# Gated sigmoid cross-attention followed by a top-4 mixture-of-experts layer

A Trainium2 kernel in Tile, and a series of changes to it. Each change is traced through the code, then its result is given.

A loop over the batches normalizes `x`, forms sigmoid attention against `kv`, adds it to `x`, writes the normalized rows to `t_rows` and the residual base to `out`, and picks four experts per token. `place` turns the choices into slots of the DRAM `table`, and two busy experts found by `choose` are started early through `look`, `turn_early`, `hidden_early` and `output_early`. The remaining work is cut into chunks of up to four 128-row blocks; `chunk` gathers rows, runs the expert's first matrix product and the later blocks of its second at one of several sizes in a `tc.Switch`, with blocks 0 and 1 of the second after it, and adds the gated rows into `out` with accumulating DMAs. PSUM is split into four tiles in `ps_h`, two slots in `ps_y` and two in `ps_t`, and expert weights turn through three places in `w1r`, `w2r` and `br`. Tile's recorded dependencies order engines and DMAs, while manual schedules keep the chosen engines in the order of the code.

## The inputs

The reference program's inputs, by name, type and shape:

~~~text
x: float32 [8, 256, 512]
ctx_2048: float32 [8, 256, 512]
g_xattn: float32 [1]
g_ffn: float32 [1]
L0_ffn_norm_w: float32 [512]
L0_ffn_gate_w: float32 [16, 512]
L0_ffn_gate_b: float32 [16]
L0_ffn_w1: float32 [16, 1024, 512]
L0_ffn_b1: float32 [16, 1024]
L0_ffn_w2: float32 [16, 512, 512]
L0_ffn_b2: float32 [16, 512]
~~~

## The kernel

This version passes the check below.

~~~python
from contextlib import ExitStack
import concourse.bass as bass
import concourse.tile as tile
from concourse import mybir
from concourse.bass import ts
from concourse.masks import make_identity
from concourse._compat import with_exitstack
F32 = mybir.dt.float32
I32 = mybir.dt.int32
U32 = mybir.dt.uint32
AF = mybir.ActivationFunctionType
ALU = mybir.AluOpType
AX = mybir.AxisListType
PSUM = bass.MemoryType.PSUM
P = 128
ALPHA = 1.702
LIMIT = 7.0
EPS = 1e-5
TOP_K = 4
SLOTS = 3
CHOOSE = 3
SEEN = (5, 6)
AHEAD = 3
@with_exitstack
def kernel_body(
    ctx: ExitStack,
    tc: tile.TileContext,
    x: bass.AP,
    kv: bass.AP,
    g_xattn: bass.AP,
    g_ffn: bass.AP,
    norm_w: bass.AP,
    gate_w: bass.AP,
    gate_b: bass.AP,
    w1: bass.AP,
    b1: bass.AP,
    w2: bass.AP,
    b2: bass.AP,
    out: bass.AP,
):
    nc = tc.nc
    ET = mybir.EngineType
    B, D, N = x.shape
    E, _, HC, _, I = w1.shape
    H = N
    IC = I // P
    DC = D // P
    NCH = N // P
    NT = B * DC
    T = NT * P
    K = TOP_K
    R = 4
    J = T // (R * P)
    SURE = E
    MAXC = (T * K + E * (R * P - 1)) // (R * P)
    assert MAXC * R < P
    GRAIN = 16
    SIZES = list(range(2 * P, R * P + 1, GRAIN))
    HALF = P // 2
    ROWS = E * NT
    out_rows = out.rearrange("b d n -> (b d) n")
    out_halves = out.rearrange("b d (g n) -> (b d g) n", g=2)
    const = ctx.enter_context(tc.tile_pool(name="const", bufs=1))
    ring = ctx.enter_context(tc.tile_pool(name="ring", bufs=1))
    one = ctx.enter_context(tc.tile_pool(name="one", bufs=1))
    ps_h = ctx.enter_context(tc.tile_pool(name="ps_h", bufs=4, space=PSUM))
    ps_y = ctx.enter_context(tc.tile_pool(name="ps_y", bufs=2, space=PSUM))
    ps_t = ctx.enter_context(tc.tile_pool(name="ps_t", bufs=2, space=PSUM))
    t_rows = tc.dram_tile([T, H], F32, name="t_rows")
    table = tc.dram_tile([ROWS * P, 2], F32, name="table")
    w1r = ring.tile([P, SLOTS, HC, 2, I], F32, name="w1r")
    w2r = ring.tile([P, SLOTS, IC, H], F32, name="w2r")
    br = ring.tile([P, SLOTS, H], F32, name="br")
    bh = ring.tile([P, 2, 2, IC], F32, name="bh")
    moe = ctx.enter_context(tc.tile_pool(name="moe", bufs=1))
    turns_of = {
        "xg": (moe, [P, H], R),
        "xT": (moe, [P, HC, R * P], 1),
        "act": (moe, [P, IC, R * P], 1),
        "ga": (moe, [P, R * P], 2),
        "v": (moe, [P, R * P], 2),
        "y": (moe, [P, H], R),
        "yh": (moe, [P, H // 2], 1),
    }
    held_tiles = {
        tag: [pool.tile(shape, F32, name=f"{tag}{i}") for i in range(n)]
        for tag, (pool, shape, n) in turns_of.items()
    }
    def buf(tag, b):
        tiles = held_tiles[tag]
        return tiles[b % len(tiles)]
    gx_raw = const.tile([P, 1], F32, name="gx_raw")
    gf_raw = const.tile([P, 1], F32, name="gf_raw")
    nw = const.tile([P, HC], F32, name="nw")
    Q = P // HC
    gw = const.tile([P, HC, Q], F32, name="gw")
    nc.vector.memset(gw, 0.0)
    b1s = const.tile([P, E, 2, IC], F32, name="b1s")
    gbc = const.tile([P, 1], F32, name="gbc")
    nc.vector.memset(gbc, 0.0)
    ident = const.tile([P, P], F32, name="ident")
    make_identity(nc, ident)
    ones = const.tile([P, P], F32, name="ones")
    nc.gpsimd.memset(ones, 1.0)
    blank = ones.bitcast(mybir.dt.bfloat16)[:, 0:P]
    ahead = const.tile([P, P], F32, name="ahead")
    nc.gpsimd.affine_select(
        out=ahead,
        in_=ones,
        pattern=[[1, P]],
        compare_op=ALU.is_gt,
        fill=0.0,
        base=0,
        channel_multiplier=-1,
    )
    behind = const.tile([P, 1], F32, name="behind")
    nc.gpsimd.memset(behind[0:HALF], 2.0 * T)
    nc.gpsimd.memset(behind[HALF:P], 2.0 * T + 1.0)
    eps = const.tile([P, 1], F32, name="eps")
    nc.gpsimd.memset(eps, EPS)
    eps2 = const.tile([P, 1], F32, name="eps2")
    nc.gpsimd.memset(eps2, EPS * EPS)
    fold = const.tile([P, E], F32, name="fold")
    nc.vector.tensor_reduce(
        fold, ident.rearrange("p (k q) -> p q k", k=HC)[:, 0:E], AX.X, ALU.add
    )
    upto = const.tile([P, P], F32, name="upto")
    nc.gpsimd.iota(
        upto, [[1, P]], base=0, channel_multiplier=0,
        allow_small_or_imprecise_dtypes=True,
    )
    tok = const.tile([P, NT], F32, name="tok")
    nc.gpsimd.iota(
        tok, [[P, NT]], base=0, channel_multiplier=1,
        allow_small_or_imprecise_dtypes=True,
    )
    steps = const.tile([P, NT - 1], F32, name="steps")
    nc.gpsimd.iota(
        steps, [[P, NT - 1]], base=P, channel_multiplier=0,
        allow_small_or_imprecise_dtypes=True,
    )
    firsts = const.tile([P, J], F32, name="firsts")
    nc.gpsimd.iota(
        firsts, [[R, J]], base=0, channel_multiplier=0,
        allow_small_or_imprecise_dtypes=True,
    )
    grains = const.tile([P, len(SIZES) - 1], F32, name="grains")
    nc.gpsimd.iota(
        grains, [[GRAIN, len(SIZES) - 1]], base=SIZES[0], channel_multiplier=0,
        allow_small_or_imprecise_dtypes=True,
    )
    unit = const.tile([P, MAXC + 1], F32, name="unit")
    nc.gpsimd.iota(
        unit, [[1, MAXC + 1]], base=0, channel_multiplier=0,
        allow_small_or_imprecise_dtypes=True,
    )
    marks = const.tile([P, P // R - 1], F32, name="marks")
    nc.gpsimd.iota(
        marks, [[R, P // R - 1]], base=R, channel_multiplier=0,
        allow_small_or_imprecise_dtypes=True,
    )
    part = const.tile([P, 1], F32, name="part")
    nc.gpsimd.iota(
        part, [[0, 1]], base=0, channel_multiplier=1,
        allow_small_or_imprecise_dtypes=True,
    )
    upper = const.tile([P, E, E], F32, name="upper")
    nc.gpsimd.memset(upper, 1.0)
    nc.gpsimd.affine_select(
        out=upper,
        in_=upper,
        pattern=[[1, E], [-1, E]],
        compare_op=ALU.is_ge,
        fill=0.0,
        base=0,
        channel_multiplier=0,
    )
    ebase = const.tile([P, E], F32, name="ebase")
    nc.gpsimd.iota(
        ebase, [[T, E]], base=0, channel_multiplier=0,
        allow_small_or_imprecise_dtypes=True,
    )
    for tag in ("xT", "act", "yh"):
        nc.gpsimd.memset(buf(tag, 0), 0.0)
    for h in range(2):
        nc.gpsimd.dma_start(
            out=table.rearrange("(h p r) c -> h p (r c)", h=2, p=P)[h],
            in_=buf("xT", 0).rearrange("p c n -> p (c n)")[:, 0:ROWS],
        )
    gx = const.tile([P, 1], F32, name="gx")
    gf = const.tile([P, 1], F32, name="gf")
    taken = [
        const.tile([P, DC, E], F32, name=f"taken{b}") for b in range(B + 1)
    ]
    nc.gpsimd.memset(taken[0], 0.0)
    def operands():
        nc.sync.dma_start(out=nw, in_=norm_w)
        nc.sync.dma_start(out=gw[:, :, 0:E], in_=gate_w)
        nc.sync.dma_start(out=b1s, in_=b1)
        nc.sync.dma_start(out=gbc[0:E], in_=gate_b.unsqueeze(1))
    def settle():
        nc.scalar.activation(gx, gx_raw, AF.Tanh)
        nc.scalar.activation(gf, gf_raw, AF.Tanh)
        nc.vector.tensor_scalar(
            b1s[:, :, 1, :], b1s[:, :, 1, :], 1.0, None, ALU.add
        )
        nc.vector.tensor_scalar(marks, marks, part, None, ALU.is_le)
        nc.vector.tensor_reduce(unit[:, MAXC : MAXC + 1], marks, AX.X, ALU.add)
        nc.vector.scalar_tensor_tensor(
            part, unit[:, MAXC : MAXC + 1], -float(R), part, ALU.mult, ALU.add
        )
    def place_of(c):
        return (c + 2) % SLOTS
    def load_hidden(e, c, part=None, **kw):
        some = slice(0, HC) if part is None else part
        nc.sync.dma_start(
            out=w1r[:, place_of(c), some],
            in_=w1[bass.ds(e, 1), :, some].rearrange("o p c s i -> p (o c) s i"),
            **kw,
        )
    def load_output(e, c, **kw):
        nc.sync.dma_start(
            out=w2r[:, place_of(c)],
            in_=w2[bass.ds(e, 1)].rearrange("o p c h -> p (o c) h"),
            **kw,
        )
        nc.sync.dma_start(
            out=br[:, place_of(c)],
            in_=b2[bass.ds(e, 1)].rearrange("o h -> (o h)").partition_broadcast(P),
            **kw,
        )
    def small(name, *shape, dtype=F32):
        return one.tile(list(shape), dtype, name=name)
    done = small("done", P, E)
    rough = [small(f"rough{i}", P, (MAXC + 1) * E) for i in range(2)]
    def turn(k, px, lo):
        xg = buf("xg", k)
        for h in range(HC):
            nc.tensor.transpose(px[:, h, :], xg[:, ts(h, P)], ident)
        nc.vector.tensor_tensor(
            buf("xT", 0)[:, :, lo : lo + P],
            px,
            nw.unsqueeze(2).to_broadcast([P, HC, P]),
            ALU.mult,
        )
    def hidden(slot, bias, i, lo, n):
        xT, act = buf("xT", 0), buf("act", 0)
        halves = []
        for h in range(2):
            ph = buf("h", 2 * i + h)
            for k in range(HC):
                nc.tensor.matmul(
                    ph[:, 0:n],
                    w1r[:, slot, k, h, ts(i, P)],
                    xT[:, k, lo : lo + n],
                    start=(k == 0),
                    stop=(k == HC - 1),
                )
            halves.append(ph)
        ga, v = buf("ga", i), buf("v", i)
        nc.vector.tensor_scalar(
            ga[:, 0:n],
            halves[0][:, 0:n],
            bias[:, 0, i : i + 1],
            LIMIT,
            ALU.add,
            ALU.min,
        )
        nc.scalar.activation(ga[:, 0:n], ga[:, 0:n], AF.Gelu_apprx_sigmoid)
        nc.vector.tensor_scalar(
            v[:, 0:n],
            halves[1][:, 0:n],
            bias[:, 1, i : i + 1],
            1.0 + LIMIT,
            ALU.add,
            ALU.min,
        )
        nc.vector.scalar_tensor_tensor(
            act[:, i, lo : lo + n], v[:, 0:n], 1.0 - LIMIT, ga[:, 0:n], ALU.max, ALU.mult
        )
    def combine(slot, py, y, lo, gate):
        act = buf("act", 0)
        for i in range(IC):
            nc.tensor.matmul(
                py,
                act[:, i, lo : lo + P],
                w2r[:, slot, i, :],
                start=(i == 0),
                stop=(i == IC - 1),
            )
        nc.vector.tensor_tensor(y, py, br[:, slot, :], ALU.add)
        nc.scalar.activation(y, y, AF.Copy, scale=gate)
    def combine_half(slot, py, y, lo, gate):
        act = buf("act", 0)
        for i in range(IC):
            for g in range(2):
                nc.tensor.matmul(
                    py[ts(g, HALF), 0 : H // 2],
                    act[:, i, lo : lo + HALF],
                    w2r[:, slot, i, ts(g, H // 2)],
                    start=(i == 0),
                    stop=(i == IC - 1),
                )
        for g in range(2):
            nc.vector.tensor_tensor(
                y[ts(g, HALF)],
                py[ts(g, HALF), 0 : H // 2],
                br[ts(g, HALF), slot, ts(g, H // 2)],
                ALU.add,
            )
        nc.scalar.activation(y, y, AF.Copy, scale=gate)
    def deliver(c, y, ids, rows=out_rows):
        put = nc.gpsimd.indirect_dma_start(
            out=rows,
            out_offset=bass.IndirectOffsetOnAxis(ap=ids, axis=0),
            in_=y,
            in_offset=None,
            compute_op=ALU.add,
            bounds_check=rows.shape[0] - 1,
            oob_is_err=False,
        )
        for other in added.setdefault(c, []):
            tc.declare_no_dep(put.ins, other.ins, reason="a row is once in a chunk")
        added[c].append(put)
    added = {}
    inorder = ctx.enter_context(ExitStack())
    inorder.enter_context(
        tc.manual_schedule(engines={ET.PE, ET.DVE, ET.Activation, ET.SP})
    )
    with tc.tile_pool(name="att", bufs=2) as ap:
        xs, kvs = {}, {}
        def load(b):
            xs[b] = ap.tile([P, DC, N], F32, tag="x", name=f"xs{b}", bufs=5)
            for c in range(DC):
                nc.sync.dma_start(out=xs[b][:, c, :], in_=x[b, ts(c, P), :])
        def load_context(b, engine=nc.sync):
            kvs[b] = ap.tile([P, DC, N], F32, tag="kv", name=f"kv{b}")
            for c in range(DC):
                engine.dma_start(out=kvs[b][:, c, :], in_=kv[b, ts(c, P), :])
        mvs = {}
        def stats(b, c, kind):
            if c == 0:
                mvs[kind, b] = ap.tile(
                    [P, DC, 2], F32, tag=f"mv{kind}", name=f"mv{kind}_{b}", bufs=3
                )
            st = ap.tile([P, 6], F32, tag="st", name=f"st{kind}_{b}_{c}", bufs=3)
            nc.vector.bn_stats(st, xs[b][:, c, :])
            nc.vector.bn_aggr(mvs[kind, b][:, c, :], st)
        sds, qs = {}, {}
        def first_root(b):
            sds[b] = ap.tile([P, DC], F32, tag="sd1", name=f"sd1_{b}")
            nc.scalar.activation(sds[b], mvs[1, b][:, :, 1], AF.Sqrt, bias=eps)
        def first_norm(b):
            mv = mvs.pop((1, b))
            rs = ap.tile([P, DC], F32, tag="rs1", name=f"rs1_{b}")
            nc.vector.reciprocal(rs, sds.pop(b))
            qs[b] = ap.tile([P, DC, N], F32, tag="q", name=f"q{b}", bufs=1)
            for c in range(DC):
                nc.vector.tensor_scalar(
                    qs[b][:, c, :],
                    xs[b][:, c, :],
                    mv[:, c, 0:1],
                    rs[:, c : c + 1],
                    ALU.subtract,
                    ALU.mult,
                )
        kvTs, scs = {}, {}
        def flip_context(b):
            kvTs[b] = ap.tile([P, NCH, D], F32, tag="kvT", name=f"kvT{b}")
            for n0 in range(0, NCH, 2):
                pt = ps_t.tile([P, 2, D], F32, tag="t", name=f"pkv{b}_{n0}")
                for k in range(2):
                    for c in range(DC):
                        nc.tensor.transpose(
                            pt[:, k, ts(c, P)], kvs[b][:, c, ts(n0 + k, P)], ident
                        )
                nc.scalar.copy(kvTs[b][:, n0 : n0 + 2, :], pt)
        def scores(b, n):
            if n == 0:
                scs[b] = ap.tile([P, NCH, N], F32, tag="sc", name=f"sc{b}")
            ps = ps_h.tile([P, N], F32, tag="h", name=f"psc{b}_{n}")
            for c in range(DC):
                nc.tensor.matmul(
                    ps,
                    qs[b][:, c, ts(n, P)],
                    kvs[b][:, c, :],
                    start=(c == 0),
                    stop=(c == DC - 1),
                )
            nc.scalar.activation(scs[b][:, n, :], ps, AF.Sigmoid, scale=D**-0.5)
        def attend(b, c):
            po = ps_y.tile([P, N], F32, tag="y", name=f"pav{b}_{c}")
            for n in range(NCH):
                nc.tensor.matmul(
                    po,
                    kvTs[b][:, n, ts(c, P)],
                    scs[b][:, n, :],
                    start=(n == 0),
                    stop=(n == NCH - 1),
                )
            nc.vector.scalar_tensor_tensor(
                xs[b][:, c, :], po, gx, xs[b][:, c, :], ALU.mult, ALU.add
            )
            stats(b, c, 2)
        us, norms = {}, {}
        def second_norm(b):
            mv = mvs.pop((2, b))
            sd = ap.tile([P, 2, DC], F32, tag="sd2", name=f"sd2_{b}")
            nc.scalar.activation(sd[:, 0, :], mv[:, :, 1], AF.Sqrt, bias=eps)
            nc.scalar.activation(
                sd[:, 1, :], mv[:, :, 1], AF.Sqrt, bias=eps2, scale=1.0 + EPS
            )
            rs = ap.tile([P, 2, DC], F32, tag="rs2", name=f"rs2_{b}")
            nc.vector.reciprocal(rs, sd)
            mr = ap.tile([P, 2, DC], F32, tag="mr", name=f"mr_{b}")
            nc.vector.scalar_tensor_tensor(
                mr,
                mv[:, :, 0].unsqueeze(1).to_broadcast([P, 2, DC]),
                -1.0,
                rs,
                ALU.mult,
                ALU.mult,
            )
            us[b] = [
                ap.tile([P, H], F32, tag="u", name=f"u{b}_{c}")
                if b % 2 == 0
                else buf("y", c)
                for c in range(DC)
            ]
            for c in range(DC):
                nc.scalar.activation(
                    us[b][c],
                    xs[b][:, c, :],
                    AF.Identity,
                    bias=mr[:, 1, c : c + 1],
                    scale=rs[:, 1, c : c + 1],
                )
                nc.sync.dma_start(
                    out=t_rows[ts(b * DC + c, P), :], in_=us[b][c]
                )
            norms[b] = ap.tile([P, 2, DC], F32, tag="ss", name=f"ss{b}")
            nc.vector.tensor_scalar(
                norms[b][:, 0, :], rs[:, 0, :], gf, 1.0, ALU.mult, ALU.add
            )
            nc.vector.tensor_scalar(norms[b][:, 1, :], mr[:, 0, :], gf, None, ALU.mult)
        def base(b):
            ss = norms.pop(b)
            for c in range(DC):
                nc.scalar.activation(
                    xs[b][:, c, :],
                    xs[b][:, c, :],
                    AF.Identity,
                    bias=ss[:, 1, c : c + 1],
                    scale=ss[:, 0, c : c + 1],
                )
                nc.sync.dma_start(
                    out=out_rows[ts(b * DC + c, P), :], in_=xs[b][:, c, :]
                )
        tTs, lTs = {}, {}
        def flip_rows(b):
            tTs[b] = ap.tile([P, HC, D], F32, tag="tT", name=f"tT{b}", bufs=1)
            for c in range(DC):
                pt = ps_t.tile([P, HC, P], F32, tag="t", name=f"ptT{b}_{c}")
                for k in range(HC):
                    nc.tensor.transpose(pt[:, k, :], us[b][c][:, ts(k, P)], ident)
                nc.vector.tensor_tensor(
                    tTs[b][:, :, ts(c, P)],
                    pt,
                    nw.unsqueeze(2).to_broadcast([P, HC, P]),
                    ALU.mult,
                )
        def logits(b):
            tT = tTs.pop(b)
            pl = ps_y.tile([P, D], F32, tag="y", name=f"pl{b}")
            for k in range(HC):
                nc.tensor.matmul(
                    pl[ts(k, Q)], gw[:, k, :], tT[:, k, :], start=True, stop=True
                )
            lTs[b] = ap.tile([P, D], F32, tag="lT", name=f"lT{b}", bufs=1)
            nc.vector.tensor_scalar(lTs[b], pl, gbc, None, ALU.add)
        picks = {}
        def pick(b):
            lT = lTs.pop(b)
            plt = ps_t.tile([P, DC, E], F32, tag="t", name=f"plt{b}")
            for c in range(DC):
                nc.tensor.matmul(
                    plt[:, c, :], lT[:, ts(c, P)], fold, start=True, stop=True
                )
            lg = ap.tile([P, DC, E], F32, tag="lg", name=f"lg{b}")
            nc.vector.tensor_copy(lg, plt)
            top = ap.tile([P, DC, 8], F32, tag="top", name=f"top{b}")
            idx = ap.tile([P, DC, 8], U32, tag="idx", name=f"idx{b}")
            for c in range(DC):
                nc.vector.max(top[:, c, :], lg[:, c, :])
            ex = ap.tile([P, DC, K], F32, tag="ex", name=f"ex{b}")
            nc.vector.tensor_tensor(
                ex,
                top[:, :, 0:K],
                top[:, :, 0:1].to_broadcast([P, DC, K]),
                ALU.subtract,
            )
            for c in range(DC):
                nc.vector.max_index(idx[:, c, :], top[:, c, :], lg[:, c, :])
            idf = ap.tile([P, DC, K], F32, tag="idf", name=f"idf{b}")
            nc.vector.tensor_copy(idf, idx[:, :, 0:K])
            sel = ap.tile([P, DC, K, E], F32, tag="sel", name=f"sel{b}")
            nc.vector.tensor_tensor(
                sel,
                upto[:, 0:E].unsqueeze(1).unsqueeze(1).to_broadcast([P, DC, K, E]),
                idf.unsqueeze(3).to_broadcast([P, DC, K, E]),
                ALU.is_equal,
            )
            mask = ap.tile([P, DC, E], F32, tag="mask", name=f"mask{b}")
            nc.vector.tensor_reduce(
                mask, sel.rearrange("p c k e -> p c e k"), AX.X, ALU.add
            )
            nc.vector.tensor_tensor(
                taken[b][:, 1, :], taken[b][:, 0, :], mask[:, 0, :], ALU.add
            )
            nc.vector.tensor_tensor(
                taken[b + 1][:, 0, :], taken[b][:, 1, :], mask[:, 1, :], ALU.add
            )
            picks[b] = ex, sel, mask
        def powers(b):
            ex, _, _ = picks[b]
            nc.scalar.activation(ex, ex, AF.Exp)
        def place(b):
            ex, sel, mask = picks.pop(b)
            pp = ps_y.tile([P, DC + 1, E], F32, tag="y", name=f"pp{b}")
            nc.tensor.matmul(pp[:, 0:DC], ahead, mask, start=True, stop=False)
            nc.tensor.matmul(pp[:, 0:DC], ones, taken[b], start=False, stop=True)
            nc.tensor.matmul(
                pp[:, DC], ones, taken[b + 1][:, 0, :], start=True, stop=True
            )
            sm = ap.tile([P, DC], F32, tag="sm", name=f"sm{b}")
            nc.vector.tensor_reduce(sm, ex, AX.X, ALU.add)
            nc.vector.reciprocal(sm, sm)
            pair = ap.tile([P, DC, K, 2], F32, tag="pair", name=f"pair{b}", bufs=B)
            nc.vector.scalar_tensor_tensor(
                pair[:, :, :, 1],
                ex,
                gf,
                sm.unsqueeze(2).to_broadcast([P, DC, K]),
                ALU.mult,
                ALU.mult,
            )
            nc.vector.tensor_copy(
                pair[:, :, :, 0],
                tok[:, ts(b, DC)].unsqueeze(2).to_broadcast([P, DC, K]),
            )
            pe = ap.tile([P, DC, E], F32, tag="pe", name=f"pe{b}")
            nc.vector.tensor_tensor(
                pe, pp[:, 0:DC], ebase.unsqueeze(1).to_broadcast([P, DC, E]), ALU.add
            )
            ws = ap.tile([P, DC, K, E], F32, tag="ws", name=f"ws{b}")
            nc.vector.tensor_tensor(
                ws, sel, pe.unsqueeze(2).to_broadcast([P, DC, K, E]), ALU.mult
            )
            slot = ap.tile([P, DC * K], F32, tag="slot", name=f"slot{b}")
            nc.vector.tensor_reduce(
                slot, ws.rearrange("p c k e -> p (c k) e"), AX.X, ALU.add
            )
            sloti = ap.tile([P, DC * K], I32, tag="sloti", name=f"sloti{b}", bufs=B)
            nc.vector.tensor_copy(sloti, slot)
            for c in range(DC):
                for k in range(K):
                    j = c * K + k
                    put = nc.gpsimd.indirect_dma_start(
                        out=table,
                        out_offset=bass.IndirectOffsetOnAxis(
                            ap=sloti[:, j : j + 1], axis=0
                        ),
                        in_=pair[:, c, k, :],
                        in_offset=None,
                    )
                    for other in puts:
                        tc.declare_no_dep(
                            put.ins, other.ins, reason="each slot is written once"
                        )
                    puts.append(put)
            if b < B - 1 and b >= CHOOSE - 1:
                counts = ap.tile([P, E], F32, tag="counts", name=f"counts{b}")
                nc.vector.tensor_copy(counts, pp[:, DC])
                return counts
            return pp[:, DC]
        puts = []
        early = {}
        chosen = small("chosen", P, 8, dtype=U32)
        picks_of = small("picks_of", P, len(SEEN), E)
        def choose(pcnt):
            key = small("key", P, E)
            nc.vector.scalar_tensor_tensor(
                key, pcnt, float(E), upto[:, 0:E], ALU.mult, ALU.subtract
            )
            most = small("most", P, 8)
            nc.vector.max(most, key)
            nc.vector.max_index(chosen, most, key)
            number = small("number", P, len(SEEN))
            nc.vector.tensor_copy(number, chosen[:, 0 : len(SEEN)])
            nc.vector.tensor_tensor(
                picks_of,
                upto[:, 0:E].unsqueeze(1).to_broadcast([P, len(SEEN), E]),
                number.unsqueeze(2).to_broadcast([P, len(SEEN), E]),
                ALU.is_equal,
            )
        def number_of(a, engine):
            return nc.values_load(
                chosen[0:1, a : a + 1],
                engines=[engine],
                min_val=0,
                max_val=E - 1,
                skip_runtime_bounds_check_because="an index of E numbers",
            )
        def load_early(a):
            e = number_of(a, ET.SP)
            return [
                lambda: load_hidden(e, a - 2, slice(0, HC // 2)),
                lambda: load_hidden(e, a - 2, slice(HC // 2, HC)),
                lambda: load_output(e, a - 2),
            ]
        def look(a, pcnt):
            mine = small(f"mine{a}", P, E)
            nc.vector.tensor_tensor(mine, pcnt, picks_of[:, a], ALU.mult)
            rows = small(f"rows{a}", P, 1)
            nc.vector.tensor_reduce(rows, mine, AX.X, ALU.add)
            there = small(f"there{a}", P, AHEAD)
            nc.vector.tensor_scalar(there, steps[:, 0:AHEAD], rows, None, ALU.is_le)
            blocks = small(f"blocks{a}", P, 1)
            nc.vector.tensor_reduce(blocks, there, AX.X, ALU.add)
            if a == 0:
                nc.vector.tensor_scalar(done, picks_of[:, a], blocks, None, ALU.mult)
            else:
                nc.vector.scalar_tensor_tensor(
                    done, picks_of[:, a], blocks, done, ALU.mult, ALU.add
                )
            e = number_of(a, ET.Pool)
            pairs = small(f"pairs{a}", P, AHEAD, 2)
            nc.gpsimd.dma_start(
                out=pairs,
                in_=table.rearrange("(e k p) c -> e p k c", e=E, p=P)[
                    bass.ds(e, 1), :, 0:AHEAD
                ].rearrange("o p k c -> p (o k) c"),
            )
            early[a] = there, pairs
        def fetch_early(a):
            there, pairs = early[a]
            source = small(f"source{a}", P, AHEAD, dtype=I32)
            nc.vector.tensor_tensor(source, pairs[:, :, 0], there, ALU.mult)
            ids = small(f"eids{a}", P, AHEAD)
            nc.vector.scalar_tensor_tensor(
                ids, pairs[:, :, 0], -float(T), there, ALU.add, ALU.mult
            )
            target = small(f"target{a}", P, AHEAD, dtype=I32)
            nc.vector.tensor_scalar(target, ids, float(T), None, ALU.add)
            early[a] = pairs, target
            for k in range(AHEAD):
                nc.gpsimd.indirect_dma_start(
                    out=buf("xg", AHEAD * a + k),
                    out_offset=None,
                    in_=t_rows[0 : SEEN[a] * D, :],
                    in_offset=bass.IndirectOffsetOnAxis(ap=source[:, k : k + 1], axis=0),
                )
            e = number_of(a, ET.DVE)
            nc.vector.tensor_copy(
                bh[:, a], b1s[:, bass.ds(e, 1)].rearrange("p o s c -> p (o s) c")
            )
        def turn_early(a):
            for k in range(AHEAD):
                if k < 2:
                    px = ps_t.tile([P, HC, P], F32, tag="t", name=f"pte{a}_{k}")
                else:
                    px = buf("h", 3).rearrange("p (c n) -> p c n", c=HC)
                turn(AHEAD * a + k, px, k * P)
        def hidden_early(a, i):
            hidden(place_of(a - 2), bh[:, a], i, 0, AHEAD * P)
        def output_early(a):
            pairs, target = early[a]
            ys = []
            for k in range(AHEAD):
                ys.append(buf("y", AHEAD * a + k))
                combine(place_of(a - 2), buf("h", k), ys[k], k * P, pairs[:, k, 1:2])
            early[a] = ys, target
        def deliver_early(a, k):
            ys, target = early[a]
            deliver(f"ahead{a}", ys[k], target[:, k : k + 1])
        pieces = {
            1: lambda: load_hidden(0, 0, slice(0, HC // 2)),
            2: lambda: load_hidden(0, 0, slice(HC // 2, HC)),
            3: lambda: load_output(0, 0),
        }
        load_context(0, nc.scalar)
        nc.scalar.activation(gx, eps, AF.Sqrt)
        load(0)
        nc.sync.dma_start(out=gx_raw, in_=g_xattn.partition_broadcast(P))
        nc.sync.dma_start(out=gf_raw, in_=g_ffn.partition_broadcast(P))
        load(1)
        load_context(1)
        operands()
        for c in range(DC):
            stats(0, c, 1)
        first_root(0)
        first_norm(0)
        settle()
        flip_context(0)
        for b in range(B):
            if b + 2 < B:
                load(b + 2)
            for n in range(NCH - 1):
                scores(b, n)
            if b + 1 < B:
                for c in range(DC):
                    stats(b + 1, c, 1)
            if b > 1:
                flip_rows(b - 2)
            scores(b, NCH - 1)
            if b > 1:
                base(b - 2)
            if b + 2 < B:
                load_context(b + 2)
            if b in pieces:
                pieces[b]()
            if b > 1:
                logits(b - 2)
            if b + 1 < B:
                first_root(b + 1)
                first_norm(b + 1)
            if b > 0:
                attend(b - 1, 0)
            if b > 1:
                pick(b - 2)
                powers(b - 2)
            if b > 0:
                attend(b - 1, 1)
            if b + 1 < B:
                flip_context(b + 1)
            if b == SEEN[0] + 2:
                fetch_early(0)
            if b > 1:
                so_far = place(b - 2)
            if b > 0:
                second_norm(b - 1)
            if b == CHOOSE + 1:
                choose(so_far)
                waiting = load_early(0) + load_early(1)
            if b > CHOOSE:
                for piece in waiting[0 : 1 if len(waiting) > 4 else 0]:
                    piece()
                    waiting = waiting[1:]
            for a in range(len(SEEN)):
                if b == SEEN[a] + 1:
                    look(a, so_far)
        held_tiles["h"] = [
            ps_h.tile([P, R * P], F32, tag="h", name=f"ph{i}") for i in range(4)
        ]
        b = B - 1
        attend(b, 0)
        attend(b, 1)
        flip_rows(b - 1)
        turn_early(0)
        logits(b - 1)
        second_norm(b)
        for piece in waiting:
            piece()
        fetch_early(1)
        hidden_early(0, 0)
        pick(b - 1)
        base(b - 1)
        powers(b - 1)
        hidden_early(0, 1)
        place(b - 1)
        flip_rows(b)
        hidden_early(0, 2)
        logits(b)
        pick(b)
        base(b)
        powers(b)
        hidden_early(0, 3)
        pcnt = place(b)
        turn_early(1)
    cnt = small("cnt", P, 2, E)
    nc.vector.tensor_copy(cnt[:, 0], pcnt)
    nc.vector.scalar_tensor_tensor(
        cnt[:, 0], done, -float(P), cnt[:, 0], ALU.mult, ALU.add
    )
    first = small("first", P, E)
    nc.vector.scalar_tensor_tensor(
        first, ebase, 1.0 / P, done, ALU.mult, ALU.add
    )
    over = rough[0][:, 0 : E * (NT - 1)].rearrange("p (e j) -> p e j", e=E)
    nc.vector.tensor_tensor(
        over,
        cnt[:, 0].unsqueeze(2).to_broadcast([P, E, NT - 1]),
        steps.unsqueeze(1).to_broadcast([P, E, NT - 1]),
        ALU.is_gt,
    )
    nc.vector.tensor_reduce(cnt[:, 1], over, AX.X, ALU.add)
    nc.vector.tensor_scalar(cnt[:, 1], cnt[:, 1], 1.0, None, ALU.add)
    many = small("many", P, E, J)
    nc.vector.tensor_tensor(
        many,
        cnt[:, 1].unsqueeze(2).to_broadcast([P, E, J]),
        firsts.unsqueeze(1).to_broadcast([P, E, J]),
        ALU.is_gt,
    )
    units = small("units", P, E)
    nc.vector.tensor_reduce(units, many, AX.X, ALU.add)
    run = rough[0][:, 0 : E * E].rearrange("p (e j) -> p e j", e=E)
    nc.vector.tensor_tensor(
        run, upper, units.unsqueeze(1).to_broadcast([P, E, E]), ALU.mult
    )
    ends = small("ends", P, E)
    nc.vector.tensor_reduce(ends, run, AX.X, ALU.add)
    C1 = MAXC + 1
    past = rough[1].rearrange("p (c e) -> p c e", e=E)
    nc.vector.tensor_tensor(
        past,
        ends.unsqueeze(1).to_broadcast([P, C1, E]),
        unit.unsqueeze(2).to_broadcast([P, C1, E]),
        ALU.is_le,
    )
    expert = small("expert", P, C1)
    nc.vector.tensor_reduce(expert, past, AX.X, ALU.add)
    nc.vector.tensor_scalar(expert, expert, float(E - 1), None, ALU.min)
    nc.vector.tensor_tensor(
        past, past, units.unsqueeze(1).to_broadcast([P, C1, E]), ALU.mult
    )
    begin = small("begin", P, C1)
    nc.vector.tensor_reduce(begin, past, AX.X, ALU.add)
    nc.vector.tensor_tensor(begin, unit, begin, ALU.subtract)
    nc.vector.tensor_scalar(begin, begin, float(R), None, ALU.mult)
    nc.vector.tensor_tensor(
        past,
        expert.unsqueeze(2).to_broadcast([P, C1, E]),
        upto[:, 0:E].unsqueeze(1).to_broadcast([P, C1, E]),
        ALU.is_equal,
    )
    output_early(0)
    whole = small("whole", P, 2, C1)
    picked = rough[0].rearrange("p (c e) -> p c e", e=E)
    for h in range(2):
        nc.vector.tensor_tensor(
            picked, past, cnt[:, h].unsqueeze(1).to_broadcast([P, C1, E]), ALU.mult
        )
        nc.vector.tensor_reduce(whole[:, h], picked, AX.X, ALU.add)
    nb = whole[:, 1]
    last = small("last", P, C1)
    nc.vector.tensor_scalar(last, nb, 1.0 - R, 0.0, ALU.add, ALU.max)
    close = small("close", P, C1)
    nc.vector.tensor_scalar(close, begin, float(R), None, ALU.add)
    ending = small("ending", P, C1)
    nc.vector.tensor_tensor(ending, close, nb, ALU.is_ge)
    nc.vector.tensor_tensor(close, close, last, ALU.min)
    nc.vector.tensor_tensor(begin, begin, last, ALU.min)
    gap = small("gap", P, C1)
    nc.vector.tensor_tensor(gap, nb, close, ALU.subtract)
    nc.vector.tensor_tensor(gap, ending, gap, ALU.mult)
    nc.vector.tensor_tensor(close, close, gap, ALU.add)
    blocks = small("blocks", P, C1)
    nc.vector.tensor_tensor(blocks, close, begin, ALU.subtract)
    rows = small("rows", P, C1)
    nc.vector.scalar_tensor_tensor(
        rows, begin, -float(P), whole[:, 0], ALU.mult, ALU.add
    )
    nc.vector.scalar_tensor_tensor(rows, blocks, float(P), rows, ALU.mult, ALU.min)
    mine = slice(MAXC, C1)
    at = small("at", P, 1)
    nc.vector.tensor_tensor(first, first, past[:, MAXC, :], ALU.mult)
    nc.vector.tensor_reduce(at, first, AX.X, ALU.add)
    nc.vector.tensor_tensor(at, at, begin[:, mine], ALU.add)
    ati = small("ati", P, 1, dtype=I32)
    nc.vector.tensor_scalar(ati, at, part, float(ROWS - 1), ALU.add, ALU.min)
    got = small("got", P, P, 2)
    nc.gpsimd.indirect_dma_start(
        out=got.rearrange("p s c -> p (s c)"),
        out_offset=None,
        in_=table.rearrange("(r s) c -> r (s c)", s=P),
        in_offset=bass.IndirectOffsetOnAxis(ap=ati, axis=0),
    )
    lim = small("lim", P, 1)
    nc.vector.scalar_tensor_tensor(
        lim, part, -float(P), rows[:, mine], ALU.mult, ALU.add
    )
    half = small("half", P, 1)
    nc.vector.tensor_scalar(half, lim, float(HALF), None, ALU.is_le)
    late = small("late", P, 1)
    nc.vector.tensor_scalar(late, part, 2.0, None, ALU.is_ge)
    nc.vector.tensor_tensor(half, half, late, ALU.mult)
    full = small("full", P, P)
    nc.vector.tensor_scalar(full, upto, lim, None, ALU.is_lt)
    hidden_early(1, 0)
    hidden_early(1, 1)
    ids = small("ids", P, P)
    nc.vector.scalar_tensor_tensor(
        ids, got[:, :, 0], -float(T), full, ALU.add, ALU.mult
    )
    gts = small("gts", P, P)
    nc.vector.tensor_tensor(gts, got[:, :, 1], full, ALU.mult)
    twice = got.rearrange("p s c -> p (s c)").rearrange("p (c s) -> p c s", c=2)
    pid = ps_t.tile([P, 4, P], F32, tag="t", name="pid")
    nc.tensor.transpose(pid[:, 0, :], ids, ident)
    nc.tensor.transpose(pid[:, 1, :], gts, ident)
    idsG = small("idsG", P, P, dtype=I32)
    nc.vector.tensor_scalar(
        idsG, pid[:, 0, :], float(T), float(T - 1), ALU.add, ALU.min
    )
    gtsT = small("gtsT", P, P)
    nc.vector.tensor_copy(gtsT, pid[:, 1, :])
    for h, some in enumerate((ids, gts)):
        nc.vector.tensor_scalar(
            twice[:, h].rearrange("p (g s) -> p g s", g=2),
            some[:, 0:HALF].unsqueeze(1).to_broadcast([P, 2, HALF]),
            half,
            None,
            ALU.mult,
        )
        nc.tensor.transpose(pid[:, 2 + h, :], twice[:, h], ident)
    two = small("two", P, P)
    nc.vector.tensor_copy(two, pid[:, 2, :])
    idsT = small("idsT", P, P, dtype=I32)
    nc.vector.scalar_tensor_tensor(
        idsT, pid[:, 0, :], float(T), two, ALU.add, ALU.subtract
    )
    idsH = small("idsH", P, P // R, dtype=I32)
    gtsH = small("gtsH", P, P // R)
    ends2 = two.rearrange("p (c k) -> p k c", k=R)
    nc.vector.tensor_tensor(gtsH, ends2[:, R - 2], ends2[:, R - 1], ALU.add)
    nc.vector.tensor_scalar(idsH, gtsH, 2.0, behind, ALU.mult, ALU.add)
    nc.vector.tensor_copy(two, pid[:, 3, :])
    nc.vector.tensor_tensor(gtsH, ends2[:, R - 2], ends2[:, R - 1], ALU.add)
    meta = small("meta", P, 3, C1, dtype=I32)
    larger = rough[0][:, 0 : C1 * (len(SIZES) - 1)].rearrange("p (c s) -> p c s", c=C1)
    nc.vector.tensor_tensor(
        larger[0:1],
        rows[0:1].unsqueeze(2).to_broadcast([1, C1, len(SIZES) - 1]),
        grains[0:1].unsqueeze(1).to_broadcast([1, C1, len(SIZES) - 1]),
        ALU.is_gt,
    )
    nc.vector.tensor_reduce(gap[0:1], larger[0:1], AX.X, ALU.add)
    nc.vector.tensor_copy(meta[0:1, 0], gap[0:1])
    nc.vector.tensor_copy(meta[0:1, 1], expert[0:1])
    nc.vector.tensor_scalar(
        meta[0:1, 2], unit[0:1], ends[0:1, E - 1 : E], None, ALU.is_lt
    )
    toti = small("toti", P, 1, dtype=I32)
    nc.vector.tensor_copy(toti[0:1], ends[0:1, E - 1 : E])
    hidden_early(1, 2)
    hidden_early(1, 3)
    inorder.close()
    held_tiles["z"] = [
        ps_y.tile([P, HC, P], F32, tag="y", name=f"pz{i}") for i in range(2)
    ]
    held_tiles["t"] = [
        ps_t.tile([P, HC, P], F32, tag="t", name=f"pt{i}") for i in range(2)
    ]
    held_tiles["x"] = held_tiles["t"] + held_tiles["z"]
    def fetch(c, k):
        q = c * R + k
        nc.gpsimd.indirect_dma_start(
            out=buf("xg", k),
            out_offset=None,
            in_=t_rows,
            in_offset=bass.IndirectOffsetOnAxis(ap=idsG[:, q : q + 1], axis=0),
        )
    BUSY = [ET.PE, ET.DVE, ET.Activation]
    def read(what, top, engines=None):
        return nc.values_load(
            what,
            engines=engines,
            min_val=0,
            max_val=top,
            skip_runtime_bounds_check_because="the lists of chunks keep it",
        )
    def size_of(c):
        which = read(meta[0:1, 0, c : c + 1], len(SIZES) - 1, BUSY)
        return {engine: which for engine in BUSY}
    def expect(c):
        tc.switch_hint(size_of(c), len(SIZES), label=f"size_{c}")
    def output_block(c, k):
        q = c * R + k
        py = buf("h", k + 2)
        combine(place_of(c), py, buf("y", k), k * P, gtsT[:, q : q + 1])
    def output_rest(c, halves):
        for k in range(2, halves // 2):
            output_block(c, k)
        if halves % 2:
            k = halves // 2
            combine_half(
                place_of(c), buf("h", k + 2), buf("yh", 0), k * P, gtsH[:, c : c + 1]
            )
        blocks = max(0, halves // 2 - 2)
        for _ in range(3 * IC - blocks * IC - halves % 2 * 2 * IC):
            nc.tensor.matmul(
                buf("h", 3)[:, 0:1], blank, blank[:, 0:1], start=True, stop=True
            )
    def deliver_block(c, k):
        q = c * R + k
        deliver(c, buf("y", k), idsT[:, q : q + 1])
    begun = small("begun", P, 3, SLOTS, dtype=I32)
    def meta_of(c):
        return begun if c < SLOTS else meta
    def bring(c, load, held):
        if c not in held:
            held[c] = (
                read(meta_of(c)[0:1, 2, c : c + 1], 1, [ET.SP]),
                read(meta_of(c)[0:1, 1, c : c + 1], E - 1, [ET.SP]),
            )
        go, e = held[c]
        load(e, c, cond=go)
    def chunk(c):
        held = {}
        if c + 1 < MAXC:
            for k in range(R):
                fetch(c + 1, k)
        e = read(meta[0:1, 1, c : c + 1], E - 1, [ET.DVE])
        nc.vector.tensor_copy(
            bh[:, c % 2], b1s[:, bass.ds(e, 1)].rearrange("p o s c -> p (o s) c")
        )
        for i in tc.Switch(size_of(c), len(SIZES), hint=f"size_{c}"):
            for n in range(IC):
                hidden(place_of(c), bh[:, c % 2], n, 0, SIZES[i])
            if c + 1 < MAXC:
                for k in range(R):
                    turn(k, buf("x", k), k * P)
            output_rest(c, -(-SIZES[i] // HALF))
        if c + SLOTS < MAXC:
            bring(c + SLOTS, load_hidden, held)
        if c + 1 < MAXC:
            expect(c + 1)
        for k in range(2, R):
            deliver_block(c, k)
        deliver(c, buf("yh", 0), idsH[:, c : c + 1], out_halves)
        for k in range(2):
            output_block(c, k)
            deliver_block(c, k)
        if c + SLOTS < MAXC:
            bring(c + SLOTS, load_output, held)
    with tc.manual_schedule():
        for k in range(R):
            fetch(0, k)
        used = read(toti[0:1, 0:1], MAXC)
        for k in range(AHEAD):
            deliver_early(0, k)
        for k in range(R):
            turn(k, buf("x", k), k * P)
        nc.vector.tensor_copy(begun[0:1], meta[0:1, :, 0:SLOTS])
        expect(0)
        output_early(1)
        for k in range(AHEAD):
            deliver_early(1, k)
        for c in range(1, SLOTS):
            held = {}
            bring(c, load_hidden, held)
            bring(c, load_output, held)
        def rest(c):
            if c == MAXC:
                return
            with tc.If(used > c):
                chunk(c)
                rest(c + 1)
        for c in range(SURE):
            chunk(c)
        rest(SURE)
_INS = [
    "x",
    "ctx_2048",
    "g_xattn",
    "g_ffn",
    "L0_ffn_norm_w",
    "L0_ffn_gate_w",
    "L0_ffn_gate_b",
    "L0_ffn_w1",
    "L0_ffn_b1",
    "L0_ffn_w2",
    "L0_ffn_b2",
]
def _laid_out(name, a):
    if name == "L0_ffn_norm_w":
        return a.reshape(-1, P).T
    if name == "L0_ffn_gate_w":
        return a.reshape(a.shape[0], -1, P).transpose(2, 1, 0)
    if name == "L0_ffn_w1":
        e, o, h = a.shape
        return a.reshape(e, o // 2, 2, h // P, P).transpose(0, 4, 3, 2, 1)
    if name == "L0_ffn_b1":
        e, o = a.shape
        return a.reshape(e, o // 2 // P, P, 2).transpose(2, 0, 3, 1)
    if name == "L0_ffn_w2":
        e, d, i = a.shape
        return a.reshape(e, d, i // P, P).transpose(0, 3, 2, 1)
    return a
def kernel(**inputs):
    import numpy as _np
    import concourse.bacc as _bacc
    import concourse.tile as _tile
    from concourse import mybir as _mybir
    from concourse.bass_utils import run_bass_kernel_spmd as _run
    nc = _bacc.Bacc("TRN2", target_bir_lowering=False, num_devices=1)
    arrays, args = {}, []
    for name in _INS:
        a = _np.ascontiguousarray(_laid_out(name, _np.asarray(inputs[name])))
        arrays[f"in_{name}_dram"] = a
        args.append(
            nc.dram_tensor(
                f"in_{name}_dram", a.shape, _mybir.dt.from_np(a.dtype), kind="ExternalInput"
            ).ap()
        )
    shape = inputs["x"].shape
    o = nc.dram_tensor("out_0_dram", shape, F32, kind="ExternalOutput").ap()
    with _tile.TileContext(nc) as tc:
        kernel_body(tc, *args, o)
    r = _run(nc, [arrays], core_ids=[0])
    return r.results[0]["out_0_dram"]
~~~

## The check

Each version is built for the chip and then run in the instruction-level simulator with its race detector on. The run must end, and the outputs must be finite and agree with the reference within bounds. A version can fail by a data race (a PSUM bank conflict among them), a semaphore race, a deadlock, NaN or inf, wrong values, a read of memory that it has not written, or a refusal by the build. The simulator fills memory that was never written with NaN and refuses most reads of bytes that still belong to an earlier tile. Tile gives a tile its slot at its first write; tiles of one tag take their slots in the order in which the code first writes them, while other ready work may be reordered; a deadlock over slots is found when the kernel is built.

## Change 1, to the kernel above

~~~diff
--- before.py
+++ after.py
@@ -91,13 +91,19 @@
         return tiles[b % len(tiles)]
     gx_raw = const.tile([P, 1], F32, name="gx_raw")
     gf_raw = const.tile([P, 1], F32, name="gf_raw")
+    nc.scalar.dma_start(out=gx_raw, in_=g_xattn.partition_broadcast(P))
+    nc.scalar.dma_start(out=gf_raw, in_=g_ffn.partition_broadcast(P))
     nw = const.tile([P, HC], F32, name="nw")
+    nc.scalar.dma_start(out=nw, in_=norm_w)
     Q = P // HC
     gw = const.tile([P, HC, Q], F32, name="gw")
     nc.vector.memset(gw, 0.0)
+    nc.scalar.dma_start(out=gw[:, :, 0:E], in_=gate_w)
     b1s = const.tile([P, E, 2, IC], F32, name="b1s")
+    nc.scalar.dma_start(out=b1s, in_=b1)
     gbc = const.tile([P, 1], F32, name="gbc")
     nc.vector.memset(gbc, 0.0)
+    nc.scalar.dma_start(out=gbc[0:E], in_=gate_b.unsqueeze(1))
     ident = const.tile([P, P], F32, name="ident")
     make_identity(nc, ident)
     ones = const.tile([P, P], F32, name="ones")
@@ -193,11 +199,6 @@
         const.tile([P, DC, E], F32, name=f"taken{b}") for b in range(B + 1)
     ]
     nc.gpsimd.memset(taken[0], 0.0)
-    def operands():
-        nc.sync.dma_start(out=nw, in_=norm_w)
-        nc.sync.dma_start(out=gw[:, :, 0:E], in_=gate_w)
-        nc.sync.dma_start(out=b1s, in_=b1)
-        nc.sync.dma_start(out=gbc[0:E], in_=gate_b.unsqueeze(1))
     def settle():
         nc.scalar.activation(gx, gx_raw, AF.Tanh)
         nc.scalar.activation(gf, gf_raw, AF.Tanh)
@@ -333,10 +334,10 @@
             xs[b] = ap.tile([P, DC, N], F32, tag="x", name=f"xs{b}", bufs=5)
             for c in range(DC):
                 nc.sync.dma_start(out=xs[b][:, c, :], in_=x[b, ts(c, P), :])
-        def load_context(b, engine=nc.sync):
+        def load_context(b):
             kvs[b] = ap.tile([P, DC, N], F32, tag="kv", name=f"kv{b}")
             for c in range(DC):
-                engine.dma_start(out=kvs[b][:, c, :], in_=kv[b, ts(c, P), :])
+                nc.sync.dma_start(out=kvs[b][:, c, :], in_=kv[b, ts(c, P), :])
         mvs = {}
         def stats(b, c, kind):
             if c == 0:
@@ -578,10 +579,6 @@
                             put.ins, other.ins, reason="each slot is written once"
                         )
                     puts.append(put)
-            if b < B - 1 and b >= CHOOSE - 1:
-                counts = ap.tile([P, E], F32, tag="counts", name=f"counts{b}")
-                nc.vector.tensor_copy(counts, pp[:, DC])
-                return counts
             return pp[:, DC]
         puts = []
         early = {}
@@ -666,10 +663,8 @@
             )
         def turn_early(a):
             for k in range(AHEAD):
-                if k < 2:
-                    px = ps_t.tile([P, HC, P], F32, tag="t", name=f"pte{a}_{k}")
-                else:
-                    px = buf("h", 3).rearrange("p (c n) -> p c n", c=HC)
+                pool, tag = (ps_t, "t") if k < 2 else (ps_y, "y")
+                px = pool.tile([P, HC, P], F32, tag=tag, name=f"pte{a}_{k}")
                 turn(AHEAD * a + k, px, k * P)
         def hidden_early(a, i):
             hidden(place_of(a - 2), bh[:, a], i, 0, AHEAD * P)
@@ -688,14 +683,10 @@
             2: lambda: load_hidden(0, 0, slice(HC // 2, HC)),
             3: lambda: load_output(0, 0),
         }
-        load_context(0, nc.scalar)
-        nc.scalar.activation(gx, eps, AF.Sqrt)
         load(0)
-        nc.sync.dma_start(out=gx_raw, in_=g_xattn.partition_broadcast(P))
-        nc.sync.dma_start(out=gf_raw, in_=g_ffn.partition_broadcast(P))
+        load_context(0)
         load(1)
         load_context(1)
-        operands()
         for c in range(DC):
             stats(0, c, 1)
         first_root(0)
~~~

This moves the small operand loads to the scalar queue at setup, loads the first context on sync, makes `place` always return `pp[:, DC]`, and gives `turn_early` a third tile from `ps_y`. Two things are to be checked: whether the slot of `pp` stays its own until `choose`, `look` and the copy into `cnt` have read it, and whether each operand load lands after any memset and before its first reader.

Tag "y" of `ps_y` has two slots. An iteration first writes `pl{b-2}`, `pav{b-1}_0`, `pav{b-1}_1` and `pp{b-2}`, in that order. `choose` reads `pp2` at `b == 4`, and `look` reads `pp4` and `pp5` at 6 and 7, each in the iteration that made it. The next "y" tile takes the other slot; `pp`'s own slot is given again only after all its accessors, these DVE reads included. `key` and `mine` pair `pp` with SBUF operands, within the one PSUM tensor input that the Trainium skill's PSUM page allows VectorE. At the end `pte1_2` takes the slot of `pl{B-1}`, which `logits` has already drained into `lTs`. `pz0` is first written after `cnt` is copied.

Both `memset` calls, on `gw` and `gbc`, stand before the loads that overlap them, so each load waits for its memset. The other four tiles have no earlier writer. `settle` reads `gx_raw`, `gf_raw` and `b1s`; `flip_rows` and `logits` read `nw`, `gw` and `gbc`; all stand later and wait for the loads. `gx` is written by `AF.Tanh` before `attend` reads it.

Verdict: it passes the check.

Result: the version passed the check.

## Change 2, on top of change 1

~~~diff
--- before.py
+++ after.py
@@ -279,7 +279,10 @@
         nc.vector.scalar_tensor_tensor(
             act[:, i, lo : lo + n], v[:, 0:n], 1.0 - LIMIT, ga[:, 0:n], ALU.max, ALU.mult
         )
-    def combine(slot, py, y, lo, gate):
+    def finish(slot, py, y, gate):
+        nc.vector.tensor_tensor(y, py, br[:, slot, :], ALU.add)
+        nc.scalar.activation(y, y, AF.Copy, scale=gate)
+    def combine(slot, py, y, lo, gate, later=False):
         act = buf("act", 0)
         for i in range(IC):
             nc.tensor.matmul(
@@ -289,8 +292,8 @@
                 start=(i == 0),
                 stop=(i == IC - 1),
             )
-        nc.vector.tensor_tensor(y, py, br[:, slot, :], ALU.add)
-        nc.scalar.activation(y, y, AF.Copy, scale=gate)
+        if not later:
+            finish(slot, py, y, gate)
     def combine_half(slot, py, y, lo, gate):
         act = buf("act", 0)
         for i in range(IC):
@@ -966,10 +969,14 @@
         return {engine: which for engine in BUSY}
     def expect(c):
         tc.switch_hint(size_of(c), len(SIZES), label=f"size_{c}")
-    def output_block(c, k):
+    def block(c, k):
         q = c * R + k
-        py = buf("h", k + 2)
-        combine(place_of(c), py, buf("y", k), k * P, gtsT[:, q : q + 1])
+        return place_of(c), buf("h", k + 2), buf("y", k), gtsT[:, q : q + 1]
+    def output_block(c, k, **kw):
+        slot, py, y, gate = block(c, k)
+        combine(slot, py, y, k * P, gate, **kw)
+    def finish_last(c):
+        finish(*block(c, 1))
     def output_rest(c, halves):
         for k in range(2, halves // 2):
             output_block(c, k)
@@ -997,8 +1004,9 @@
             )
         go, e = held[c]
         load(e, c, cond=go)
+    held = {}
     def chunk(c):
-        held = {}
+        held[c] = {}
         if c + 1 < MAXC:
             for k in range(R):
                 fetch(c + 1, k)
@@ -1007,24 +1015,28 @@
             bh[:, c % 2], b1s[:, bass.ds(e, 1)].rearrange("p o s c -> p (o s) c")
         )
         for i in tc.Switch(size_of(c), len(SIZES), hint=f"size_{c}"):
+            if c > 0:
+                finish_last(c - 1)
             for n in range(IC):
                 hidden(place_of(c), bh[:, c % 2], n, 0, SIZES[i])
             if c + 1 < MAXC:
                 for k in range(R):
                     turn(k, buf("x", k), k * P)
             output_rest(c, -(-SIZES[i] // HALF))
+        if c > 0:
+            deliver_block(c - 1, 1)
+            if c - 1 + SLOTS < MAXC:
+                bring(c - 1 + SLOTS, load_output, held[c - 1])
         if c + SLOTS < MAXC:
-            bring(c + SLOTS, load_hidden, held)
+            bring(c + SLOTS, load_hidden, held[c])
         if c + 1 < MAXC:
             expect(c + 1)
         for k in range(2, R):
             deliver_block(c, k)
         deliver(c, buf("yh", 0), idsH[:, c : c + 1], out_halves)
-        for k in range(2):
-            output_block(c, k)
-            deliver_block(c, k)
-        if c + SLOTS < MAXC:
-            bring(c + SLOTS, load_output, held)
+        output_block(c, 0)
+        deliver_block(c, 0)
+        output_block(c, 1, later=True)
     with tc.manual_schedule():
         for k in range(R):
             fetch(0, k)
@@ -1039,15 +1051,21 @@
         for k in range(AHEAD):
             deliver_early(1, k)
         for c in range(1, SLOTS):
-            held = {}
-            bring(c, load_hidden, held)
-            bring(c, load_output, held)
+            first_held = {}
+            bring(c, load_hidden, first_held)
+            bring(c, load_output, first_held)
+        def conclude(c):
+            finish_last(c)
+            deliver_block(c, 1)
         def rest(c):
             if c == MAXC:
+                conclude(c - 1)
                 return
-            with tc.If(used > c):
+            with tc.If(used > c) as more:
                 chunk(c)
                 rest(c + 1)
+            with more.Else():
+                conclude(c - 1)
         for c in range(SURE):
             chunk(c)
         rest(SURE)
~~~

This defers the bias add, gate scaling and delivery of each chunk's block 1, and its place's next `load_output`, into the following chunk or a closing `conclude`. Two things are to be checked: whether `buf("h", 3)` and `br` keep that block's values until `finish_last` reads them, and whether every path through `tc.If` and `Else` finishes and delivers each block 1 exactly once.

`output_block(c, 1, later=True)` fills `buf("h", 3)` as the last work of chunk `c`. Chunk `c + 1` then issues only gathers, register loads and the `bh` copy before its `tc.Switch`, and every case opens with `finish_last(c - 1)` for its own `c`. The next writer of `buf("h", 3)` is `hidden` at `n = 1`, tile 2*1+1; the one-column matmuls of `output_rest` come later still. Both wait for the DVE read. `br` at `place_of(c)` is rewritten by the load for chunk `c + 3`, the same index modulo `SLOTS`, and that `bring` now stands after the Switch holding the read. `held[c - 1]` keeps that load's registers from chunk `c - 1`.

Every expert has at least one unit, so `used` is at least `E`, which is `SURE`. With `used` equal to n, chunks 1 to n-1 finish and deliver blocks of chunks 0 to n-2, each in one Switch case and one `deliver_block(c - 1, 1)`. Chunk n-1 is closed by the `Else` of `used > n`, or by `c == MAXC` when n is `MAXC`. Only one of these branches runs, so each block 1 is added once.

Verdict: it passes the check.

Result: the version passed the check.

## Change 3, to the kernel above

~~~diff
--- before.py
+++ after.py
@@ -578,10 +578,6 @@
                             put.ins, other.ins, reason="each slot is written once"
                         )
                     puts.append(put)
-            if b < B - 1 and b >= CHOOSE - 1:
-                counts = ap.tile([P, E], F32, tag="counts", name=f"counts{b}")
-                nc.vector.tensor_copy(counts, pp[:, DC])
-                return counts
             return pp[:, DC]
         puts = []
         early = {}
@@ -666,10 +662,8 @@
             )
         def turn_early(a):
             for k in range(AHEAD):
-                if k < 2:
-                    px = ps_t.tile([P, HC, P], F32, tag="t", name=f"pte{a}_{k}")
-                else:
-                    px = buf("h", 3).rearrange("p (c n) -> p c n", c=HC)
+                pool, tag = (ps_t, "t") if k < 2 else (ps_y, "y")
+                px = pool.tile([P, HC, P], F32, tag=tag, name=f"pte{a}_{k}")
                 turn(AHEAD * a + k, px, k * P)
         def hidden_early(a, i):
             hidden(place_of(a - 2), bh[:, a], i, 0, AHEAD * P)
~~~

This drops the copy into `counts`, so `place` always returns `pp[:, DC]`, and `turn_early` takes its third transpose tile from `ps_y` instead of `buf("h", 3)`. Two things are to be checked: whether `pp` keeps its slot in each batch until `choose` and `look` have read it, and whether the last `pp` survives the first write of `pte1_2` until `cnt` is copied.

`so_far = place(b - 2)` is set anew in every iteration with `b > 1`, before `choose` and `look` stand in the code. `choose` therefore reads `pp2` at `b == 4`, and `look` reads `pp4` at `b == 6` and `pp5` at `b == 7`. Tag "y" has two slots, and `pp` is the last "y" tile of its iteration. The tile after it needs only the other slot, left by `pav{b-1}_1`, which `attend` has read into `xs`. Reusing `pp`'s slot waits for `pe` and, in the batches they read, for `key` or `mine` on DVE; these wait on no later PE work, so no circle forms. Each has `pp` as its single PSUM input.

After the loop the "y" order ends with `pte0_2`, `pl{B-2}`, `pp{B-2}`, `pl{B-1}`, `pp{B-1}`, `pte1_2`. `pl{B-1}` is read into `lTs` before `pick(b)`, so its slot serves `pte1_2` while `pp{B-1}` stays live. `tensor_copy(cnt[:, 0], pcnt)` follows `turn_early(1)`, and the next tile, `pz0`, is first written in the later `turn`. `pte1_2` has the shape `pz0` takes from this tag, so it fits the slot.

Verdict: it passes the check.

Result: the version passed the check.

## Change 4, on top of change 1

~~~diff
--- before.py
+++ after.py
@@ -91,10 +91,7 @@
         return tiles[b % len(tiles)]
     gx_raw = const.tile([P, 1], F32, name="gx_raw")
     gf_raw = const.tile([P, 1], F32, name="gf_raw")
-    nc.scalar.dma_start(out=gx_raw, in_=g_xattn.partition_broadcast(P))
-    nc.scalar.dma_start(out=gf_raw, in_=g_ffn.partition_broadcast(P))
     nw = const.tile([P, HC], F32, name="nw")
-    nc.scalar.dma_start(out=nw, in_=norm_w)
     Q = P // HC
     gw = const.tile([P, HC, Q], F32, name="gw")
     nc.vector.memset(gw, 0.0)
@@ -279,7 +276,7 @@
         nc.vector.scalar_tensor_tensor(
             act[:, i, lo : lo + n], v[:, 0:n], 1.0 - LIMIT, ga[:, 0:n], ALU.max, ALU.mult
         )
-    def combine(slot, py, y, lo, gate):
+    def combine(slot, py, y, lo, gate, late=False):
         act = buf("act", 0)
         for i in range(IC):
             nc.tensor.matmul(
@@ -289,8 +286,12 @@
                 start=(i == 0),
                 stop=(i == IC - 1),
             )
-        nc.vector.tensor_tensor(y, py, br[:, slot, :], ALU.add)
-        nc.scalar.activation(y, y, AF.Copy, scale=gate)
+        if late:
+            nc.gpsimd.tensor_tensor(y, py, br[:, slot, :], ALU.add)
+            nc.gpsimd.tensor_scalar(y, y, gate, None, ALU.mult)
+        else:
+            nc.vector.tensor_tensor(y, py, br[:, slot, :], ALU.add)
+            nc.scalar.activation(y, y, AF.Copy, scale=gate)
     def combine_half(slot, py, y, lo, gate):
         act = buf("act", 0)
         for i in range(IC):
@@ -969,7 +970,7 @@
     def output_block(c, k):
         q = c * R + k
         py = buf("h", k + 2)
-        combine(place_of(c), py, buf("y", k), k * P, gtsT[:, q : q + 1])
+        combine(place_of(c), py, buf("y", k), k * P, gtsT[:, q : q + 1], k == 1)
     def output_rest(c, halves):
         for k in range(2, halves // 2):
             output_block(c, k)
~~~

This deletes the scalar-queue loads of `gx_raw`, `gf_raw` and `nw`, and moves the bias add and gate scaling of each chunk's block 1 to `nc.gpsimd`. Two things are to be checked: whether `gx_raw`, `gf_raw` and `nw` are written before `settle` and `turn` read them, and whether every operand of the `nc.gpsimd` instructions in `combine`, `py` included, lies in memory that engine can access.

In the version it starts from, three scalar-queue DMAs are the only writers of `gx_raw`, `gf_raw` and `nw`: no `operands` function is left, and nothing on the sync queue loads them. The diff deletes all three. `settle` still applies `AF.Tanh` to `gx_raw` and `gf_raw`, and `flip_rows` and `turn` still multiply by `nw`. These readers read memory that the kernel has not written. A run needs a finished build, though.

`late` is true only for `k == 1`. `output_rest` calls `output_block` from `k = 2`, and `output_early` keeps the default, so the first late call is in `chunk(0)`, in its closing `for k in range(2)`. There `py = buf("h", k + 2)` is `buf("h", 3)`, the tile `ph3`, taken from `ps_h` with `space=PSUM`. `nc.gpsimd.tensor_tensor(y, py, br[:, slot, :], ALU.add)` names it as first input. The Trainium skill's PSUM page states that GpSimd has no path to PSUM and that such an operand fails verification. The build stops on this add.

Verdict: the build refuses it.

Result: the version was refused by the build.

~~~text
ValueError: I-3531 (InstTensorTensor): ins[0], tensor 'ph3_1419', is in PSUM, which the Pool engine (nc.gpsimd) cannot read or write, and the compiler refuses it. Issue this instruction on nc.vector or nc.scalar, or give it a tensor in SBUF
  line 1053, in kernel_body: chunk(c)
  line 1025, in chunk: output_block(c, k)
  line 973, in output_block: combine(place_of(c), py, buf("y", k), k * P, gtsT[:, q : q + 1], k == 1)
  line 290, in combine: nc.gpsimd.tensor_tensor(y, py, br[:, slot, :], ALU.add)
~~~

## Change 5, on top of change 1

~~~diff
--- before.py
+++ after.py
@@ -279,7 +279,7 @@
         nc.vector.scalar_tensor_tensor(
             act[:, i, lo : lo + n], v[:, 0:n], 1.0 - LIMIT, ga[:, 0:n], ALU.max, ALU.mult
         )
-    def combine(slot, py, y, lo, gate):
+    def combine(slot, py, y, lo, gate, late=False):
         act = buf("act", 0)
         for i in range(IC):
             nc.tensor.matmul(
@@ -289,8 +289,12 @@
                 start=(i == 0),
                 stop=(i == IC - 1),
             )
-        nc.vector.tensor_tensor(y, py, br[:, slot, :], ALU.add)
-        nc.scalar.activation(y, y, AF.Copy, scale=gate)
+        if late:
+            nc.gpsimd.tensor_tensor(y, py, br[:, slot, :], ALU.add)
+            nc.gpsimd.tensor_scalar(y, y, gate, None, ALU.mult)
+        else:
+            nc.vector.tensor_tensor(y, py, br[:, slot, :], ALU.add)
+            nc.scalar.activation(y, y, AF.Copy, scale=gate)
     def combine_half(slot, py, y, lo, gate):
         act = buf("act", 0)
         for i in range(IC):
@@ -969,7 +973,7 @@
     def output_block(c, k):
         q = c * R + k
         py = buf("h", k + 2)
-        combine(place_of(c), py, buf("y", k), k * P, gtsT[:, q : q + 1])
+        combine(place_of(c), py, buf("y", k), k * P, gtsT[:, q : q + 1], k == 1)
     def output_rest(c, halves):
         for k in range(2, halves // 2):
             output_block(c, k)
~~~

This gives `combine` a `late` flag, set for block 1 of each chunk, that runs the bias add and gate scaling on `nc.gpsimd` instead of the vector and scalar engines. Two things are to be checked: whether `y` is fully scaled before `deliver_block` sends it, and whether every operand of the two `nc.gpsimd` instructions, `py` included, lies in memory that engine can access.

For block 1, `nc.gpsimd.tensor_tensor` writes `y`, which is `buf("y", 1)`. `nc.gpsimd.tensor_scalar(y, y, gate, None, ALU.mult)` then reads and rewrites the same tile. In `chunk` the call `deliver_block(c, k)` follows `output_block(c, k)`, and its `indirect_dma_start` has `in_=y`. The multiply depends on the add and the DMA on the multiply through recorded accesses to `y`, so the order of scaling and delivery holds.

The scaling's operands are `y` from `moe` and a column of `gtsT` from `one`, both SBUF pools, and `br` comes from the SBUF pool `ring`. `py` is different: `output_block` sets `py = buf("h", k + 2)`, and for `k == 1` this is `ph3`, made by `ps_h.tile` in a pool opened with `space=PSUM`. `chunk(0)` reaches this call in its last loop, `for k in range(2)`. By the Trainium skill's PSUM page, GpSimd has neither a read nor a write port to PSUM, and an instruction of that engine with a PSUM operand is rejected. `nc.gpsimd.tensor_tensor(y, py, br[:, slot, :], ALU.add)` is such an instruction, so the kernel cannot be built.

Verdict: the build refuses it.

Result: the version was refused by the build.

~~~text
ValueError: I-3534 (InstTensorTensor): ins[0], tensor 'ph3_1422', is in PSUM, which the Pool engine (nc.gpsimd) cannot read or write, and the compiler refuses it. Issue this instruction on nc.vector or nc.scalar, or give it a tensor in SBUF
  line 1056, in kernel_body: chunk(c)
  line 1028, in chunk: output_block(c, k)
  line 976, in output_block: combine(place_of(c), py, buf("y", k), k * P, gtsT[:, q : q + 1], k == 1)
  line 293, in combine: nc.gpsimd.tensor_tensor(y, py, br[:, slot, :], ALU.add)
~~~
